# A change to a kernel

A Trainium2 kernel in raw Bass. Each change is traced through the code before it is run; then its result is given, and at the end why.

## The inputs

The reference program's inputs, by name, type and shape:

~~~text
dense_ctx: float32 [1024, 16]
ids: int32 [1024, 39]
tbl_0: float32 [12500, 16]
tbl_1: float32 [12500, 16]
tbl_2: float32 [125000, 16]
tbl_3: float32 [12500, 16]
tbl_4: float32 [1000, 16]
tbl_5: float32 [1250, 16]
tbl_6: float32 [1250, 16]
tbl_7: float32 [12500, 16]
tbl_8: float32 [1250, 16]
tbl_9: float32 [12500, 16]
tbl_10: float32 [125000, 16]
tbl_11: float32 [125000, 16]
tbl_12: float32 [12500, 16]
tbl_13: float32 [1000, 16]
tbl_14: float32 [125000, 16]
tbl_15: float32 [125000, 16]
tbl_16: float32 [125000, 16]
tbl_17: float32 [1000, 16]
tbl_18: float32 [125000, 16]
tbl_19: float32 [1250, 16]
tbl_20: float32 [1250, 16]
tbl_21: float32 [12500, 16]
tbl_22: float32 [1000, 16]
tbl_23: float32 [1000, 16]
tbl_24: float32 [1000, 16]
tbl_25: float32 [1000, 16]
tbl_26: float32 [12500, 16]
tbl_27: float32 [125000, 16]
tbl_28: float32 [1250, 16]
tbl_29: float32 [125000, 16]
tbl_30: float32 [1000, 16]
tbl_31: float32 [1250, 16]
tbl_32: float32 [1000, 16]
tbl_33: float32 [12500, 16]
tbl_34: float32 [12500, 16]
tbl_35: float32 [12500, 16]
tbl_36: float32 [1250, 16]
tbl_37: float32 [1250, 16]
tbl_38: float32 [125000, 16]
W_top1: float32 [400, 512]
b_top1: float32 [512]
W_top2: float32 [512, 256]
b_top2: float32 [256]
W_top3: float32 [256, 1]
L0_rec_f0: float32 [1521, 128]
L0_rec_f1: float32 [4992, 128]
L0_rec_f2: float32 [4992, 128]
~~~

## The kernel

This version passes the check below. Parts that the changes do not touch are left out, as marked.

~~~python
import concourse.bass as bass
from concourse import mybir
from contextlib import ExitStack
FP32 = mybir.dt.float32
F32R = mybir.dt.float32r
I32 = mybir.dt.int32
ALU = mybir.AluOpType
ACT = mybir.ActivationFunctionType
AX = mybir.AxisListType
B, F, D, H = 1024, 39, 16, 128
N1, N2, ND = 512, 256, 16
P = 128
BLK_B = P // D
TILE_B = 4 * BLK_B
QUADS = B // P
TILES, BLOCKS = 4, 16
COLS = 4 * P
REP = 3
FX = F + 1
KPART = REP * F
SHIFTS = F // 2 + 1
PAIRK = (SHIFTS + REP - 1) // REP
LAST_ROWS = (SHIFTS - REP * (PAIRK - 1)) * F
XT_ROWS = 2 * F
X_STEP = XT_ROWS
X_LOADS, WIDE_STORES, DIAG_LOADS = 1, 3, BLK_B
PIECES = 10
A_PIECES = [0, 2, 4, 6, 8]
D_PIECES = [1, 3, 5, 7, 9]
D_OPS = sum(min(4, F - 4 * q) for q in D_PIECES)
PARTS = 4 * len(A_PIECES)
WARM_UP = 14
TREE = 3
BANKS = 5
S_PAIR = [3 + 4 * k for k in range(PAIRK)]
S_HIGH = [x + 1 for x in S_PAIR]
S_LOW = [x + 2 for x in S_PAIR]
S_SUM = [x + 7 for x in S_PAIR]
S_G = [2, 12, 22, 32]
S_G_FIRST = [2, 12, 22, 38]
# ... lines 41 to 47 left out
S_Y = 55
G_LAG = 3
Q_HALVE, Q_FINISH = 7, 8
FIELDS = 4
GATHERS = (F + FIELDS - 1) // FIELDS
WIDE = F + 20
S_X = [14, 20, 30, 20]
def rows_of(k):
    return KPART if k < PAIRK - 1 else LAST_ROWS
def cin_kernel(nc, t, out):
    ctx = ExitStack()
    with ctx:
        def sb(name, shape, dt=FP32):
            return ctx.enter_context(nc.sbuf_tensor(name, shape, dt))
        def bank(name):
            return ctx.enter_context(nc.psum_tensor(name, [P, 512], FP32))
        def sem(name):
            return ctx.enter_context(nc.semaphore(name))
# ... lines 66 to 68 left out
        w1_hi = sb("w1_hi", [P, F * H], F32R)
        w1_lo = sb("w1_lo", [P, F * H], F32R)
        w2 = sb("w2", [P, F, H])
        wt1 = sb("wt1", [P, 4, N1])
        wt2 = sb("wt2", [P, N1 // P, N2])
        wt3 = sb("wt3", [P, N2 // P])
        bt1 = sb("bt1", [P, N1 // P])
        bt2 = sb("bt2", [P, N2 // P])
        dense = sb("dense", [P, B])
        ids = sb("ids", [P, B // TILE_B, GATHERS], I32)
        first_row = sb("first_row", [P, GATHERS], I32)
        rows = [sb(f"rows{i}", [P, GATHERS], I32) for i in range(2)]
        emb = [sb(f"emb{i}", [P, GATHERS, D]) for i in range(2)]
        x_cols = [sb(f"x_cols{i}", [P, 4, FX]) for i in range(TILES)]
        x_rep = [sb(f"x_rep{i}", [KPART, COLS]) for i in range(2)]
        partners = [sb(f"partners{i}", [KPART, PAIRK, COLS]) for i in range(2)]
        pairs = [sb(f"pairs{i}", [KPART, COLS]) for i in range(2)]
# ... lines 86 to 92 left out
        x_diag = [sb(f"x_diag{i}", [P, 4, BLK_B, FX]) for i in range(2)]
        G = sb("G", [P, TILES, FX, TILE_B])
# ... lines 95 to 99 left out
        pieces = [bank(f"pieces{i}") for i in range(BANKS)]
        xbank = bank("xbank")
        cur1_bank = bank("cur1_bank")
        gbank = bank("gbank")
        h_sums = [xbank[:, m * P:(m + 1) * P] for m in range(N1 // P)]
        h1_last = [pieces[m][:, 0:P] for m in range(N1 // P)]
        h2_last = [pieces[4][:, m * P:(m + 1) * P] for m in range(N2 // P)]
        w0_raw = partners[1][:, 0:2, :].rearrange("p j c -> p (j c)")[:, 0:PAIRK * H].rearrange(
            "p (k m) -> p k m", m=H)
        w0_swapped = partners[1][:, 2:4, :].rearrange("p j c -> p (j c)")[:, 0:PAIRK * H].rearrange(
            "p (k m) -> p k m", m=H)
        w1_raw = [(parts[i][:, 0:n, :], slice(i * PARTS * H, (i * PARTS + n) * H))
                  for i, n in ((0, PARTS), (1, F - PARTS))]
        shift_rows = G[0:F].rearrange("p t f b -> p (t f b)")[:, 0:PAIRK * KPART].rearrange(
            "p (k r) -> p k r", r=KPART)
        x_wide = t["x_wide"]
        const_loaded = sem("const_loaded")
        w0_loaded = sem("w0_loaded")
        w1_loaded = sem("w1_loaded")
        top_loaded = sem("top_loaded")
        ids_loaded = sem("ids_loaded")
        first_row_loaded = sem("first_row_loaded")
        zeros_set = sem("zeros_set")
        w0_summed = sem("w0_summed")
        w0_hi_ready = sem("w0_hi_ready")
        w0_lo_ready = sem("w0_lo_ready")
        w1_hi_ready = sem("w1_hi_ready")
        w1_lo_ready = sem("w1_lo_ready")
        gathered = [sem(f"gathered{i}") for i in range(2)]
        rows_ready = sem("rows_ready")
        ones_set = sem("ones_set")
        x_rep_loaded = [sem(f"x_rep_loaded{i}") for i in range(2)]
        transposed = sem("transposed")
        x_cols_ready = sem("x_cols_ready")
        first_partners = sem("first_partners")
        wide_stored = sem("wide_stored")
        partners_loaded = [sem(f"partners_loaded{i}") for i in range(2)]
        pairs_ready = sem("pairs_ready")
        pairs_hi_ready = sem("pairs_hi_ready")
        pairs_lo_ready = sem("pairs_lo_ready")
        pairs_used = sem("pairs_used")
        cur1_hi_ready = sem("cur1_hi_ready")
# ... lines 142 to 150 left out
        diag_cleared = sem("diag_cleared")
# ... lines 152 to 163 left out
        block = ctx.enter_context(nc.Block())
        def wait(eng, s, value):
            if not isinstance(value, int) or value > 0:
                eng.wait_ge(s, value)
        def value(eng, v):
            if not isinstance(v, int):
                eng.compute_val(v)
            return v
        def over_quads(eng, quad):
            for u in range(QUADS):
                quad(u, u == 0, u == QUADS - 1)
        @block.sync
        def _(sp):
            sp.dma_start(ids[:], t["ids"]).then_inc(ids_loaded, 16)
            sp.dma_start(first_row[:], t["first_row"]).then_inc(first_row_loaded, 16)
            for part, cols in w1_raw:
                sp.dma_start(part, t["w1"][cols, :].rearrange("(f g) m -> g f m", g=H)).then_inc(w1_loaded, 16)
            sp.dma_start(ident[:], t["ident"]).then_inc(const_loaded, 16)
            sp.dma_start(shift_rows, t["shift_rows"]).then_inc(const_loaded, 16)
            whole = KPART * (PAIRK - 1)
            sp.dma_start(w0_raw[:, 0:PAIRK - 1, :],
                         t["w0"][0:whole, :].rearrange("(k p) m -> p k m", p=KPART)).then_inc(w0_loaded, 16)
            sp.dma_start(w0_raw[0:LAST_ROWS, PAIRK - 1, :], t["w0"][whole:, :]).then_inc(w0_loaded, 16)
            sp.dma_start(w0_swapped[F:KPART, 0, :], t["w0_swapped"][0:KPART - F, :]).then_inc(w0_loaded, 16)
            sp.dma_start(w0_swapped[:, 1:PAIRK - 1, :], t["w0_swapped"][KPART - F:whole - F, :].rearrange(
                "(k p) m -> p k m", p=KPART)).then_inc(w0_loaded, 16)
            sp.dma_start(w0_swapped[0:LAST_ROWS, PAIRK - 1, :], t["w0_swapped"][whole - F:, :]
                         ).then_inc(w0_loaded, 16)
            def store_tile(tile, i):
                gathers = value(sp, (tile - i % 2) * GATHERS * 8 + GATHERS * 16)
                flat = x_wide[bass.ds(tile, 1), :, :]
                src = emb[i % 2]
                sp.wait_ge(gathered[i % 2], gathers)
                whole = bass.AP(flat.tensor, flat.offset, [[D, P], [FIELDS * COLS, GATHERS], [1, D]])
                sp.dma_start(whole, src[:]).then_inc(wide_stored, 16)
                some = bass.AP(flat.tensor, flat.offset + (F + 1) * COLS, [[D, (FIELDS - 1) * TILE_B], [1, D]])
                sp.dma_start(some, src[TILE_B:P, 0, :]).then_inc(wide_stored, 16)
                more = bass.AP(flat.tensor, flat.offset + (F + FIELDS) * COLS, [[D, P], [FIELDS * COLS, 4], [1, D]])
                sp.dma_start(more, src[:, 1:5, :]).then_inc(wide_stored, 16)
            def load_x(tile, i):
                stored = value(sp, (tile + 1) * WIDE_STORES * 16)
                used, turned = value(sp, (tile - 1) * PAIRK), value(sp, tile - 1)
                wait(sp, pairs_ready, used)
                wait(sp, x_cols_ready, turned)
                sp.wait_ge(wide_stored, stored)
                first = x_wide[bass.ds(tile, 1), 0:F, :].rearrange("o r c -> (o r) c")
                for r in range(REP):
                    sp.dma_start(x_rep[i % 2][r * F:(r + 1) * F, :], first).then_inc(x_rep_loaded[i % 2], 16)
            def load_partners(tile, i):
                for r in range(REP):
                    steps = len(range(r, SHIFTS, REP))
                    first = x_wide[bass.ds(tile, 1), r:r + F, :].rearrange("o r c -> (o r) c")
                    src = bass.AP(first.tensor, first.offset, [[COLS, F], [REP * COLS, steps], [1, COLS]])
                    sp.dma_start(partners[i % 2][r * F:(r + 1) * F, 0:steps, :], src
                                 ).then_inc(partners_loaded[i % 2], 16)
            def load_diag(tile, i):
                turned, used = value(sp, tile + 1), value(sp, (tile - 1) * 4)
                sp.wait_ge(x_cols_ready, turned)
                wait(sp, g_ready, used)
                for b in range(BLK_B):
                    at = slice(b * D, (b + 1) * D)
                    sp.dma_start(x_diag[i % 2][at, :, b, :], x_cols[i][at]).then_inc(x_diag_loaded[i % 2], 16)
            store_tile(0, 0)
            load_x(0, 0)
            sp.dma_start(w2[:], t["w2"].rearrange("(f g) m -> g f m", g=H)).then_inc(top_loaded, 16)
            sp.dma_start(wt1[:], t["wt1"].rearrange("(k p) n -> p k n", p=P)).then_inc(top_loaded, 16)
            sp.dma_start(wt2[:], t["wt2"].rearrange("(k p) n -> p k n", p=P)).then_inc(top_loaded, 16)
            sp.dma_start(wt3[:], t["wt3"]).then_inc(top_loaded, 16)
            sp.dma_start(bt1[:], t["bt1"]).then_inc(top_loaded, 16)
            sp.dma_start(bt2[:], t["bt2"]).then_inc(top_loaded, 16)
            sp.dma_start(dense[:], t["dense"]).then_inc(top_loaded, 16)
            store_tile(1, 1)
            load_x(1, 1)
            sp.wait_ge(w0_lo_ready, 1)
            load_partners(1, 1)
            sp.wait_ge(diag_cleared, 2)
            load_diag(0, 0)
            def quad(u, first, last):
                for i in range(TILES):
                    tile, ahead = u * TILES + i, not (last and i >= TILES - 2)
                    if ahead:
                        store_tile(tile + 2, (i + 2) % TILES)
                        load_x(tile + 2, (i + 2) % TILES)
                        load_partners(tile + 2, (i + 2) % TILES)
                    if not (last and i == TILES - 1):
                        load_diag(tile + 1, (i + 1) % TILES)
            over_quads(sp, quad)
            sp.wait_ge(y_copied, QUADS)
            sp.dma_start(out, y).then_inc(out_stored, 16)
            sp.wait_ge(out_stored, 16)
        @block.gpsimd
        def _(pool):
            def find_rows(tile, i):
                wait(pool, gathered[i % 2], value(pool, (tile - i % 2) * GATHERS * 8))
                wait(pool, wide_stored, value(pool, (tile - 1) * WIDE_STORES * 16))
                pool.tensor_tensor(rows[i % 2][:], ids[:, bass.ds(tile, 1), :].rearrange("p o j -> p (o j)"),
                                   first_row[:], ALU.add).then_inc(rows_ready, 1)
                pool.wait_ge(rows_ready, value(pool, tile + 1))
            def gather(tile, i, j):
                pool.indirect_dma_start(
                    emb[i % 2][:, j, :], None, t["table"],
                    bass.IndirectOffsetOnAxis(ap=rows[i % 2][:, j:j + 1], axis=0)).then_inc(gathered[i % 2], 16)
            def add_parts(u, n):
                g, v, out4 = u * BLOCKS + n, parts[n % 2], tails[n % 2]
                pool.wait_ge(prod_done, (g + 1) * len(A_PIECES))
                pool.wait_ge(acc_done, (g + 1) * D_OPS)
                pool.tensor_tensor(v[:, 0:8], v[:, 0:8], v[:, 8:16], ALU.add).then_inc(tree_done, 1)
                pool.wait_ge(tree_done, g * TREE + 1)
                pool.tensor_tensor(v[:, 0:4], v[:, 0:4], v[:, 4:8], ALU.add).then_inc(tree_done, 1)
                wait(pool, cur2_ready, g - 1)
                pool.wait_ge(tree_done, g * TREE + 2)
                pool.tensor_tensor(out4[:], v[:, 0:4], v[:, 16:20], ALU.add).then_inc(tree_done, 1)
            pool.wait_ge(ids_loaded, 16)
            pool.wait_ge(first_row_loaded, 16)
            for tile in range(2):
                find_rows(tile, tile)
                for j in range(GATHERS):
                    gather(tile, tile, j)
                if tile == 0:
                    for i in range(2):
                        pool.memset(x_diag[i][:], 0.0).then_inc(diag_cleared, 1)
                    for i in range(TILES):
                        pool.memset(x_cols[i][:, :, F:FX], 1.0).then_inc(ones_set, 1)
            find_rows(2, 2)
            for j in range(GATHERS):
                gather(2, 2, j)
            find_rows(3, 3)
            def quad(u, first, last):
                for n in range(BLOCKS):
                    i, k = n // 4, n % 4
                    tile = u * TILES + i + 3
                    if not (last and i >= 1):
                        for j in range(GATHERS * k // 4, GATHERS * (k + 1) // 4):
                            gather(tile, i + 3, j)
                    if k == 3 and not last:
                        find_rows(tile + 1, i + 4)
                    if not (last and n == BLOCKS - 1):
                        add_parts(u, n)
            over_quads(pool, quad)
        @block.scalar
        def _(act):
            def weigh_piece(u, n, q):
                g, i = u * BLOCKS + n, A_PIECES.index(q)
                k = g * len(A_PIECES) + i
                if i == 0:
                    wait(act, tree_done, (g - 1) * TREE)
                    act.wait_ge(x_cols_ready, u * TILES + n // 4 + 1)
                act.wait_ge(l2a_ready, k + 1)
                src = pieces[(n * PIECES + q) % BANKS]
                for r in range(4):
# ... lines 314 to 317 left out
            def copy_x_cols(tile, i):
                act.wait_ge(transposed, tile + 1)
                wait(act, acc_done, (tile - 3) * 4 * D_OPS)
                if i >= 2:
                    wait(act, x_diag_loaded[i % 2], (tile - i) // 2 * 16 * DIAG_LOADS)
                else:
                    wait(act, x_diag_loaded[i % 2], (tile - i - 2) // 2 * 16 * DIAG_LOADS)
                src = xbank[:, 0:4 * X_STEP].rearrange("p (j f) -> p j f", f=X_STEP)
                nc.scalar.activation(x_cols[i][:, :, 0:F], src[:, :, 0:F], ACT.Copy).then_inc(x_cols_ready, 1)
            def take_pairs_high(tile, i, k):
                g, buf, rows = tile * PAIRK + k, (i * PAIRK + k) % 2, rows_of(k)
                act.wait_ge(pairs_ready, g + 1)
                wait(act, pairs_used, g - 1)
                nc.scalar.activation(pairs_hi[buf][0:rows, :], pairs[buf][0:rows, :], ACT.Copy
                                     ).then_inc(pairs_hi_ready, 1)
            def copy_cur1_hi(tile, i):
                act.wait_ge(pairs_used, (tile + 1) * PAIRK)
                wait(act, l2d_ready, (tile - 1) * 4 * len(D_PIECES))
                nc.scalar.activation(cur1_hi[i % 2][:], cur1_bank[:], ACT.Copy).then_inc(cur1_hi_ready, 1)
            def copy_g(u, n):
                g = u * BLOCKS + n
                act.wait_ge(g_ready, g + 1)
                if n == 0:
                    wait(act, l3_copied, u)
                dst = G[:, n // 4, :, (n % 4) * BLK_B:(n % 4 + 1) * BLK_B]
                nc.scalar.activation(dst, gbank[:, 0:FX * BLK_B].rearrange("p (b f) -> p f b", f=FX),
                                     ACT.Copy).then_inc(g_copied, 1)
            def copy_l3(u):
                act.wait_ge(l3_ready, u + 1)
                wait(act, y_ready, u)
                nc.scalar.activation(sum2.rearrange("p (t b) -> p t b", b=TILE_B), G[:, :, F, :], ACT.Copy)
                nc.scalar.activation(sum3, xbank[:, 0:P], ACT.Copy).then_inc(l3_copied, 1)
            def relu1(u, half, sums=h_sums):
                act.wait_ge(top_loaded, 7 * 16)
                act.wait_ge(h1_ready, u + 1)
                wait(act, h2_ready, u)
                for m in range(half * N1 // P // 2, (half + 1) * N1 // P // 2):
                    last = nc.scalar.activation(h1[:, m, :], sums[m], ACT.Relu,
                                                bias=bt1[:, m:m + 1])
                last.then_inc(h1_copied, 1)
            def relu2(u, sums=h_sums):
                act.wait_ge(h2_ready, u + 1)
                act.wait_ge(h1_ready, u + 1)
                for m in range(N2 // P):
                    last = nc.scalar.activation(h2[:, m, :], sums[m], ACT.Relu,
                                                bias=bt2[:, m:m + 1])
                last.then_inc(h2_copied, 1)
            def copy_y(u):
                act.wait_ge(y_ready, u + 1)
                nc.scalar.activation(sum1[0:1, bass.ds(u * P, P)], xbank[0:1, 0:P], ACT.Copy).then_inc(y_copied, 1)
            act.wait_ge(w1_loaded, 2 * 16)
            for part, cols in w1_raw:
                last = nc.scalar.activation(w1_hi[:, cols], part.rearrange("p f m -> p (f m)"), ACT.Copy)
            last.then_inc(w1_hi_ready, 1)
            act.wait_ge(w0_summed, 1)
            nc.scalar.activation(w0_hi[:, 0:PAIRK - 1, :], w0_raw[:, 0:PAIRK - 1, :], ACT.Copy)
            nc.scalar.activation(w0_hi[0:LAST_ROWS, PAIRK - 1, :], w0_raw[0:LAST_ROWS, PAIRK - 1, :], ACT.Copy
                                 ).then_inc(w0_hi_ready, 1)
            act.wait_ge(ones_set, TILES)
            copy_x_cols(0, 0)
            for k in range(PAIRK):
                take_pairs_high(0, 0, k)
            copy_cur1_hi(0, 0)
            act.wait_ge(w1_lo_ready, 1)
            def quad(u, first, last):
                for i in range(TILES):
                    tile, more = u * TILES + i, not (last and i == TILES - 1)
                    for s in range(4 * PIECES):
                        n, q = 4 * i + s // PIECES, s % PIECES
                        if q in A_PIECES:
                            weigh_piece(u, n, q)
                        if more and s in S_HIGH:
                            take_pairs_high(tile + 1, i + 1, S_HIGH.index(s))
                        if more and s == S_X[i] + 1:
                            copy_x_cols(tile + 1, (i + 1) % TILES)
                        if s - 1 in (S_G_FIRST if i == 0 else S_G):
                            if n >= G_LAG:
                                copy_g(u, n - G_LAG)
                            elif not first:
                                copy_g(u - 1, BLOCKS + n - G_LAG)
                        at = 4 * PIECES * i + s
                        if not first:
                            if at == S_L3_COPY:
                                copy_l3(u - 1)
                            if at in S_RELU1:
                                relu1(u - 1, S_RELU1.index(at))
                            if at == S_RELU2:
                                relu2(u - 1)
                            if at - 1 == S_Y:
                                copy_y(u - 1)
                        if more and s == S_SUM[-1] + 1:
                            copy_cur1_hi(tile + 1, i + 1)
# ... lines 410 to 419 left out
        def _(dve):
            def sum_piece(u, n, q):
                g, i = u * BLOCKS + n, D_PIECES.index(q)
                if i == 0:
                    dve.wait_ge(prod_done, g * len(A_PIECES) + 1)
                dve.wait_ge(l2d_ready, g * len(D_PIECES) + i + 1)
                src = pieces[(n * PIECES + q) % BANKS]
                for r in range(min(4, F - 4 * q)):
                    f, e = 4 * q + r, 4 * i + r
                    acc = parts[n % 2][:, r, :]
                    if i > 0 and r % 2 == 0:
                        dve.wait_ge(acc_done, g * D_OPS + min(e - 2, D_OPS))
                    nc.vector.scalar_tensor_tensor(acc, src[:, r * H:(r + 1) * H], x_cols[n // 4][:, n % 4, f:f + 1],
                                                   acc, ALU.mult, ALU.add).then_inc(acc_done, 1)
            def make_pairs(tile, i, k):
                g, buf, rows = tile * PAIRK + k, (i * PAIRK + k) % 2, rows_of(k)
                if k == 0:
                    dve.wait_ge(x_rep_loaded[i % 2], (tile - i % 2) * 8 * REP + 16 * REP)
                    dve.wait_ge(partners_loaded[i % 2], (tile - i % 2) * 8 * REP + i % 2 * 16 * REP)
                wait(dve, pairs_lo_ready, g - 1)
                nc.vector.tensor_tensor(pairs[buf][0:rows, :], partners[i % 2][0:rows, k, :], x_rep[i % 2][0:rows, :],
                                        ALU.mult).then_inc(pairs_ready, 1)
            def make_first_pairs(k):
                rows = rows_of(k)
                dve.wait_ge(x_rep_loaded[0], 16 * REP)
                dve.wait_ge(first_partners, k + 1)
                wait(dve, pairs_lo_ready, k - 1)
                nc.vector.tensor_tensor(pairs[k % 2][0:rows, :], pieces[k % BANKS][0:rows, :], x_rep[0][0:rows, :],
                                        ALU.mult).then_inc(pairs_ready, 1)
            def take_pairs_low(tile, i, k):
                g, buf, rows = tile * PAIRK + k, (i * PAIRK + k) % 2, rows_of(k)
                dve.wait_ge(pairs_hi_ready, g + 1)
                wait(dve, pairs_used, g - 1)
                nc.vector.tensor_tensor(pairs_lo[buf][0:rows, :], pairs[buf][0:rows, :],
                                        pairs_hi[buf][0:rows, :].bitcast(FP32), ALU.subtract
                                        ).then_inc(pairs_lo_ready, 1)
            def take_cur1(tile, col, i):
                dve.wait_ge(cur1_hi_ready, tile + 1)
                nc.vector.tensor_tensor(cur1_lo[i % 2][:], cur1_bank[:], cur1_hi[i % 2][:].bitcast(FP32),
                                        ALU.subtract).then_inc(cur1_lo_ready, 1)
                nc.vector.tensor_reduce(sum1[:, bass.ds(col, TILE_B)],
                                        cur1_bank[:].rearrange("p (b d) -> p b d", d=D), AX.X, ALU.add
                                        ).then_inc(sum1_ready, 1)
            def add_last_parts():
                g, v, out4 = QUADS * BLOCKS - 1, parts[(BLOCKS - 1) % 2], tails[(BLOCKS - 1) % 2]
                dve.wait_ge(prod_done, (g + 1) * len(A_PIECES))
                dve.wait_ge(acc_done, (g + 1) * D_OPS)
                nc.vector.tensor_tensor(v[:, 0:8], v[:, 0:8], v[:, 8:16], ALU.add).then_inc(tree_done, 1)
                dve.wait_ge(tree_done, g * TREE + 1)
                nc.vector.tensor_tensor(v[:, 0:4], v[:, 0:4], v[:, 4:8], ALU.add).then_inc(tree_done, 1)
                dve.wait_ge(cur2_ready, g - 1)
                dve.wait_ge(tree_done, g * TREE + 2)
                nc.vector.tensor_tensor(out4[:], v[:, 0:4], v[:, 16:20], ALU.add).then_inc(tree_done, 1)
            def halve_tails(u, n):
                g, v = u * BLOCKS + n, tails[n % 2]
                dve.wait_ge(tree_done, (g + 1) * TREE)
                nc.vector.tensor_tensor(v[:, 0:2], v[:, 0:2], v[:, 2:4], ALU.add).then_inc(halved, 1)
            def finish_cur2(u, n):
                g, v = u * BLOCKS + n, tails[n % 2]
                wait(dve, g_ready, g - 1)
                dve.wait_ge(halved, g + 1)
                nc.vector.tensor_tensor(cur2[n % 2][:], v[:, 0], v[:, 1], ALU.add).then_inc(cur2_ready, 1)
            nc.vector.memset(w0_swapped[0:F, 0, :], 0.0).then_inc(zeros_set, 1)
            dve.wait_ge(w0_loaded, 5 * 16)
            dve.wait_ge(zeros_set, 1)
            for rows, ks in ((KPART, slice(0, PAIRK - 1)), (LAST_ROWS, slice(PAIRK - 1, PAIRK))):
                last = nc.vector.tensor_tensor(w0_raw[0:rows, ks, :], w0_raw[0:rows, ks, :], w0_swapped[0:rows, ks, :],
                                               ALU.add)
            last.then_inc(w0_summed, 1)
            dve.wait_ge(w0_hi_ready, 1)
            for rows, ks in ((KPART, slice(0, PAIRK - 1)), (LAST_ROWS, slice(PAIRK - 1, PAIRK))):
                last = nc.vector.tensor_tensor(w0_lo[0:rows, ks, :], w0_raw[0:rows, ks, :],
                                               w0_hi[0:rows, ks, :].bitcast(FP32), ALU.subtract)
            last.then_inc(w0_lo_ready, 1)
            dve.wait_ge(w1_hi_ready, 1)
            for part, cols in w1_raw:
                last = nc.vector.tensor_tensor(w1_lo[:, cols], part.rearrange("p f m -> p (f m)"),
                                               w1_hi[:, cols].bitcast(FP32), ALU.subtract)
            last.then_inc(w1_lo_ready, 1)
            make_first_pairs(0)
            for k in range(1, PAIRK):
                make_first_pairs(k)
                take_pairs_low(0, 0, k - 1)
            take_pairs_low(0, 0, PAIRK - 1)
            take_cur1(0, 0, 0)
            def quad(u, first, last):
                for i in range(TILES):
                    tile, more = u * TILES + i, not (last and i == TILES - 1)
                    for s in range(4 * PIECES):
                        n, q = 4 * i + s // PIECES, s % PIECES
                        if q in D_PIECES:
                            sum_piece(u, n, q)
                        if q in (Q_HALVE, Q_FINISH):
                            step = halve_tails if q == Q_HALVE else finish_cur2
                            if n >= 2:
                                step(u, n - 2)
                            elif not first:
                                step(u - 1, BLOCKS + n - 2)
                        if more and s in S_PAIR:
                            make_pairs(tile + 1, i + 1, S_PAIR.index(s))
                        if more and s in S_LOW:
                            take_pairs_low(tile + 1, i + 1, S_LOW.index(s))
                        if more and s == S_SUM[-1] + 2:
                            take_cur1(tile + 1, (tile + 1) * TILE_B, i + 1)
# ... lines 524 to 530 left out
        def _(pe):
            def transpose_x(tile, i, first=True):
                pe.wait_ge(x_rep_loaded[i % 2], (tile - i % 2) * 8 * REP + 16 * REP)
                wait(pe, x_cols_ready, tile)
                if i == 2 and not first:
                    pe.wait_ge(y_copied, (tile - i) // TILES)
                for j in range(4):
                    last = nc.tensor.transpose(xbank[:, j * X_STEP:(j + 1) * X_STEP],
                                               x_rep[i % 2][0:XT_ROWS, j * P:(j + 1) * P], ident[0:XT_ROWS, 0:XT_ROWS])
                last.then_inc(transposed, 1)
            def shift_first(k):
                if k == 0:
                    pe.wait_ge(x_rep_loaded[0], 16 * REP)
                wait(pe, pairs_ready, k - BANKS + 1)
                nc.tensor.matmul(pieces[k % BANKS][0:rows_of(k), :], shift_rows[:, k, 0:rows_of(k)], x_rep[0][0:F, :],
                                 start=True, stop=True).then_inc(first_partners, 1)
            def sum_pairs(tile, i, k):
                g, buf, rows = tile * PAIRK + k, (i * PAIRK + k) % 2, rows_of(k)
                pe.wait_ge(pairs_lo_ready, g + 1)
                if k == 0:
                    wait(pe, cur1_lo_ready, tile)
                    wait(pe, sum1_ready, tile)
                hi, lo = pairs_hi[buf][0:rows, :], pairs_lo[buf][0:rows, :]
                nc.tensor.matmul(cur1_bank[:], w0_hi[0:rows, k, :], hi, start=k == 0, stop=False)
                nc.tensor.matmul(cur1_bank[:], w0_lo[0:rows, k, :], hi, start=False, stop=False)
                nc.tensor.matmul(cur1_bank[:], w0_hi[0:rows, k, :], lo, start=False, stop=k == PAIRK - 1
                                 ).then_inc(pairs_used, 1)
            def layer2_piece(u, n, q):
# ... lines 559 to 561 left out
                if back in D_PIECES:
                    wait(pe, acc_done, g * D_OPS + min(4 * (D_PIECES.index(back) + 1), D_OPS))
                else:
                    wait(pe, prod_done, g * len(A_PIECES) + A_PIECES.index(back) + 1)
                lo, hi = cur1_lo[n // 4 % 2], cur1_hi[n // 4 % 2]
                cols = slice(n % 4 * P, (n % 4 + 1) * P)
# ... lines 568 to 572 left out
            def make_g(u, n):
                g = u * BLOCKS + n
                pe.wait_ge(cur2_ready, g + 1)
                if n % 4 == 0:
                    tile = u * TILES + n // 4
                    pe.wait_ge(x_diag_loaded[n // 4 % 2], (tile - n // 4 % 2) * 8 * DIAG_LOADS + 16 * DIAG_LOADS)
                wait(pe, g_copied, g)
                nc.tensor.matmul(gbank[:, 0:FX * BLK_B], cur2[n % 2][:], x_diag[n // 4 % 2][:, n % 4].rearrange("p b f -> p (b f)"),
                                 start=True, stop=True).then_inc(g_ready, 1)
            def layer3(u, step, tiles):
                if step == 0:
                    pe.wait_ge(top_loaded, 7 * 16)
                    pe.wait_ge(g_copied, (u + 1) * BLOCKS)
                    pe.wait_ge(x_cols_ready, tiles)
                for f in range(step * L3_STEP, (step + 1) * L3_STEP):
                    last = nc.tensor.matmul(xbank[:, 0:P], w2[:, f, :], G[:, :, f, :], start=f == 0, stop=f == F - 1)
                if step == F // L3_STEP - 1:
                    last.then_inc(l3_ready, 1)
            def top1_early(u, m, sums):
                dst, ms = sums[m], slice(m * P, (m + 1) * P)
                if m == 0:
                    pe.wait_ge(sum1_ready, (u + 1) * TILES)
                nc.tensor.matmul(dst, wt1[:, 0, ms], sum1[:, bass.ds(u * P, P)], start=True, stop=False)
                nc.tensor.matmul(dst, wt1[:, 3, ms], dense[:, bass.ds(u * P, P)], start=False, stop=False)
            def top1_late(u, m, sums):
                dst, ms = sums[m], slice(m * P, (m + 1) * P)
                nc.tensor.matmul(dst, wt1[:, 1, ms], sum2, start=False, stop=False)
                last = nc.tensor.matmul(dst, wt1[:, 2, ms], sum3, start=False, stop=True)
                if m == N1 // P - 1:
                    last.then_inc(h1_ready, 1)
            def top2(u, m, sums=h_sums):
                pe.wait_ge(h1_copied, (u + 1) * 2)
                for k in range(N1 // P):
                    last = nc.tensor.matmul(sums[m], wt2[:, k, m * P:(m + 1) * P], h1[:, k, :],
                                            start=k == 0, stop=k == N1 // P - 1)
                if m == N2 // P - 1:
                    last.then_inc(h2_ready, 1)
            def top3(u):
                pe.wait_ge(h2_copied, u + 1)
                for k in range(N2 // P):
                    last = nc.tensor.matmul(xbank[0:1, 0:P], wt3[:, k:k + 1], h2[:, k, :], start=k == 0,
                                            stop=k == N2 // P - 1)
                last.then_inc(y_ready, 1)
            def warm_up(count, bank):
                for _ in range(count):
                    nc.tensor.matmul(bank[:], w1_hi[:, 0:P], w1_hi[:, 0:512], start=True, stop=True)
            pe.wait_ge(w1_hi_ready, 1)
            pe.wait_ge(gathered[0], GATHERS * 16)
            warm_up(WARM_UP, pieces[0])
            pe.wait_ge(const_loaded, 2 * 16)
            ahead = BANKS
            for k in range(ahead):
                shift_first(k)
                if k == 1:
                    transpose_x(0, 0)
            pe.wait_ge(w0_hi_ready, 1)
            pe.wait_ge(w0_lo_ready, 1)
            for k in range(PAIRK):
                sum_pairs(0, 0, k)
                if k + ahead < PAIRK:
                    shift_first(k + ahead)
            warm_up(6, pieces[4])
            pe.wait_ge(w1_hi_ready, 1)
            pe.wait_ge(w1_lo_ready, 1)
            def quad(u, first, last):
                for i in range(TILES):
                    tile, more = u * TILES + i, not (last and i == TILES - 1)
                    pe.wait_ge(cur1_hi_ready, tile + 1)
                    pe.wait_ge(cur1_lo_ready, tile + 1)
                    for s in range(4 * PIECES):
                        n, q = 4 * i + s // PIECES, s % PIECES
                        layer2_piece(u, n, q)
                        if more and s == S_X[i]:
                            transpose_x(tile + 1, (i + 1) % TILES, first)
                        if more and s in S_SUM:
                            sum_pairs(tile + 1, i + 1, S_SUM.index(s))
                        if s in (S_G_FIRST if i == 0 else S_G):
                            if n >= G_LAG:
                                make_g(u, n - G_LAG)
                            elif not first:
                                make_g(u - 1, BLOCKS + n - G_LAG)
                        at = 4 * PIECES * i + s
                        if not first:
                            if at in S_L3:
                                layer3(u - 1, S_L3.index(at), u * TILES + 2)
                            if at in S_H1:
                                if at == S_H1[0]:
                                    pe.wait_ge(l3_copied, u)
                                top1_early(u - 1, S_H1.index(at), h_sums)
                                top1_late(u - 1, S_H1.index(at), h_sums)
                            if at in S_H2:
                                top2(u - 1, S_H2.index(at))
                            if at == S_Y:
                                top3(u - 1)
            over_quads(pe, quad)
            u = QUADS - 1
            pe.wait_ge(cur1_lo_ready, QUADS * TILES)
            pe.wait_ge(sum1_ready, QUADS * TILES)
            warm_up(4, cur1_bank)
            make_g(u, BLOCKS - 3)
            warm_up(4, cur1_bank)
            make_g(u, BLOCKS - 2)
            pe.wait_ge(acc_done, QUADS * BLOCKS * D_OPS)
            pe.wait_ge(prod_done, QUADS * BLOCKS * len(A_PIECES))
            for m in range(N1 // P):
                top1_early(u, m, h1_last)
# ... lines 679 to 688 left out
def kernel(**inputs):
# ... lines 690 to 694 left out
    rows = np.concatenate([i * F + (i + s) % F for s in range(SHIFTS)])
# ... lines 696 to 700 left out
    ids = by_field.reshape(B // TILE_B, TILE_B, GATHERS, FIELDS).transpose(3, 1, 0, 2).reshape(P, B // TILE_B, GATHERS)
    first_row = np.repeat(begins[field].reshape(GATHERS, FIELDS).T, TILE_B, axis=0)
    wt1 = np.zeros((4 * P, N1), np.float32)
    wt1[0:3 * P + ND] = np.asarray(inputs["W_top1"])
    dense = np.zeros((P, B), np.float32)
    dense[0:ND] = np.asarray(inputs["dense_ctx"]).T
    k, row = np.arange(PAIRK)[:, None], np.arange(KPART)[None, :]
    source = (row % F + REP * k + row // F) % F
    shift_rows = (np.arange(F)[:, None, None] == source).astype(np.float32)
    def by_partition(v):
        return np.ascontiguousarray(np.asarray(v).reshape(-1, P).T)
    arrays = {
        "ids": np.ascontiguousarray(ids), "first_row": np.ascontiguousarray(first_row),
        "w0": w0[rows], "w0_swapped": w0[swapped],
        "w1": np.asarray(inputs["L0_rec_f1"]), "w2": np.asarray(inputs["L0_rec_f2"]),
        "wt1": wt1, "bt1": by_partition(inputs["b_top1"]),
        "wt2": np.asarray(inputs["W_top2"]), "bt2": by_partition(inputs["b_top2"]),
        "wt3": by_partition(inputs["W_top3"]),
# ... lines 719 to 723 left out
    t = {k: nc.dram_tensor(f"in_{k}", v.shape, mybir.dt.from_np(v.dtype), kind="ExternalInput").ap()
         for k, v in arrays.items()}
    t["x_wide"] = nc.dram_tensor("x_wide", (B // TILE_B, WIDE, COLS), FP32, kind="Internal").ap()
    out = nc.dram_tensor("out", (1, B), FP32, kind="ExternalOutput").ap()
# ... lines 728 to 731 left out
~~~

## The check

Each version is built for the chip and then run in the instruction-level simulator with its race detector on. The run must end, and the outputs must be finite and agree with the reference within bounds. A version can fail by a data race, a semaphore race, a deadlock, NaN or inf, wrong values, a read of memory that it has not written, or a refusal by the build. The simulator fills memory that was never written with NaN and refuses most reads of bytes that still belong to an earlier tile.

## Change 1, to the kernel above

~~~diff
--- before.py
+++ after.py
@@ -23,7 +23,7 @@
 LAST_ROWS = (SHIFTS - REP * (PAIRK - 1)) * F
 XT_ROWS = 2 * F
 X_STEP = XT_ROWS
-X_LOADS, WIDE_STORES, DIAG_LOADS = 1, 3, BLK_B
+X_LOADS, WIDE_STORES, DIAG_LOADS = 1, 2, BLK_B
 PIECES = 10
 A_PIECES = [0, 2, 4, 6, 8]
 D_PIECES = [1, 3, 5, 7, 9]
@@ -110,12 +110,13 @@
             "p (k m) -> p k m", m=H)
         w1_raw = [(parts[i][:, 0:n, :], slice(i * PARTS * H, (i * PARTS + n) * H))
                   for i, n in ((0, PARTS), (1, F - PARTS))]
-        shift_rows = G[0:F].rearrange("p t f b -> p (t f b)")[:, 0:PAIRK * KPART].rearrange(
+        shift_rows = G[0:KPART].rearrange("p t f b -> p (t f b)")[:, 0:PAIRK * KPART].rearrange(
             "p (k r) -> p k r", r=KPART)
+        first_banks = pieces + [gbank]
         x_wide = t["x_wide"]
         const_loaded = sem("const_loaded")
         w0_loaded = sem("w0_loaded")
-        w1_loaded = sem("w1_loaded")
+        w1_loaded = [sem(f"w1_loaded{i}") for i in range(2)]
         top_loaded = sem("top_loaded")
         ids_loaded = sem("ids_loaded")
         first_row_loaded = sem("first_row_loaded")
@@ -132,6 +133,7 @@
         transposed = sem("transposed")
         x_cols_ready = sem("x_cols_ready")
         first_partners = sem("first_partners")
+        rows_stored = sem("rows_stored")
         wide_stored = sem("wide_stored")
         partners_loaded = [sem(f"partners_loaded{i}") for i in range(2)]
         pairs_ready = sem("pairs_ready")
@@ -176,10 +178,7 @@
         def _(sp):
             sp.dma_start(ids[:], t["ids"]).then_inc(ids_loaded, 16)
             sp.dma_start(first_row[:], t["first_row"]).then_inc(first_row_loaded, 16)
-            for part, cols in w1_raw:
-                sp.dma_start(part, t["w1"][cols, :].rearrange("(f g) m -> g f m", g=H)).then_inc(w1_loaded, 16)
             sp.dma_start(ident[:], t["ident"]).then_inc(const_loaded, 16)
-            sp.dma_start(shift_rows, t["shift_rows"]).then_inc(const_loaded, 16)
             whole = KPART * (PAIRK - 1)
             sp.dma_start(w0_raw[:, 0:PAIRK - 1, :],
                          t["w0"][0:whole, :].rearrange("(k p) m -> p k m", p=KPART)).then_inc(w0_loaded, 16)
@@ -189,27 +188,29 @@
                 "(k p) m -> p k m", p=KPART)).then_inc(w0_loaded, 16)
             sp.dma_start(w0_swapped[0:LAST_ROWS, PAIRK - 1, :], t["w0_swapped"][whole - F:, :]
                          ).then_inc(w0_loaded, 16)
+            for (part, cols), loaded in zip(w1_raw, w1_loaded):
+                sp.dma_start(part, t["w1"][cols, :].rearrange("(f g) m -> g f m", g=H)).then_inc(loaded, 16)
+            sp.dma_start(shift_rows, t["shift_rows"]).then_inc(const_loaded, 16)
             def store_tile(tile, i):
                 gathers = value(sp, (tile - i % 2) * GATHERS * 8 + GATHERS * 16)
                 flat = x_wide[bass.ds(tile, 1), :, :]
                 src = emb[i % 2]
                 sp.wait_ge(gathered[i % 2], gathers)
                 whole = bass.AP(flat.tensor, flat.offset, [[D, P], [FIELDS * COLS, GATHERS], [1, D]])
-                sp.dma_start(whole, src[:]).then_inc(wide_stored, 16)
+                sp.dma_start(whole, src[:]).then_inc(rows_stored, 16)
                 some = bass.AP(flat.tensor, flat.offset + (F + 1) * COLS, [[D, (FIELDS - 1) * TILE_B], [1, D]])
                 sp.dma_start(some, src[TILE_B:P, 0, :]).then_inc(wide_stored, 16)
                 more = bass.AP(flat.tensor, flat.offset + (F + FIELDS) * COLS, [[D, P], [FIELDS * COLS, 4], [1, D]])
                 sp.dma_start(more, src[:, 1:5, :]).then_inc(wide_stored, 16)
             def load_x(tile, i):
-                stored = value(sp, (tile + 1) * WIDE_STORES * 16)
-                used, turned = value(sp, (tile - 1) * PAIRK), value(sp, tile - 1)
-                wait(sp, pairs_ready, used)
-                wait(sp, x_cols_ready, turned)
-                sp.wait_ge(wide_stored, stored)
+                wait(sp, pairs_ready, (tile - 1) * PAIRK)
+                wait(sp, x_cols_ready, tile - 1)
+                sp.wait_ge(rows_stored, (tile + 1) * 16)
                 first = x_wide[bass.ds(tile, 1), 0:F, :].rearrange("o r c -> (o r) c")
                 for r in range(REP):
                     sp.dma_start(x_rep[i % 2][r * F:(r + 1) * F, :], first).then_inc(x_rep_loaded[i % 2], 16)
             def load_partners(tile, i):
+                sp.wait_ge(wide_stored, (tile + 1) * WIDE_STORES * 16)
                 for r in range(REP):
                     steps = len(range(r, SHIFTS, REP))
                     first = x_wide[bass.ds(tile, 1), r:r + F, :].rearrange("o r c -> (o r) c")
@@ -225,13 +226,6 @@
                     sp.dma_start(x_diag[i % 2][at, :, b, :], x_cols[i][at]).then_inc(x_diag_loaded[i % 2], 16)
             store_tile(0, 0)
             load_x(0, 0)
-            sp.dma_start(w2[:], t["w2"].rearrange("(f g) m -> g f m", g=H)).then_inc(top_loaded, 16)
-            sp.dma_start(wt1[:], t["wt1"].rearrange("(k p) n -> p k n", p=P)).then_inc(top_loaded, 16)
-            sp.dma_start(wt2[:], t["wt2"].rearrange("(k p) n -> p k n", p=P)).then_inc(top_loaded, 16)
-            sp.dma_start(wt3[:], t["wt3"]).then_inc(top_loaded, 16)
-            sp.dma_start(bt1[:], t["bt1"]).then_inc(top_loaded, 16)
-            sp.dma_start(bt2[:], t["bt2"]).then_inc(top_loaded, 16)
-            sp.dma_start(dense[:], t["dense"]).then_inc(top_loaded, 16)
             store_tile(1, 1)
             load_x(1, 1)
             sp.wait_ge(w0_lo_ready, 1)
@@ -247,6 +241,16 @@
                         load_partners(tile + 2, (i + 2) % TILES)
                     if not (last and i == TILES - 1):
                         load_diag(tile + 1, (i + 1) % TILES)
+                    if first and i == 0:
+                        load_top()
+            def load_top():
+                sp.dma_start(w2[:], t["w2"].rearrange("(f g) m -> g f m", g=H)).then_inc(top_loaded, 16)
+                sp.dma_start(wt1[:], t["wt1"].rearrange("(k p) n -> p k n", p=P)).then_inc(top_loaded, 16)
+                sp.dma_start(wt2[:], t["wt2"].rearrange("(k p) n -> p k n", p=P)).then_inc(top_loaded, 16)
+                sp.dma_start(wt3[:], t["wt3"]).then_inc(top_loaded, 16)
+                sp.dma_start(bt1[:], t["bt1"]).then_inc(top_loaded, 16)
+                sp.dma_start(bt2[:], t["bt2"]).then_inc(top_loaded, 16)
+                sp.dma_start(dense[:], t["dense"]).then_inc(top_loaded, 16)
             over_quads(sp, quad)
             sp.wait_ge(y_copied, QUADS)
             sp.dma_start(out, y).then_inc(out_stored, 16)
@@ -255,7 +259,8 @@
         def _(pool):
             def find_rows(tile, i):
                 wait(pool, gathered[i % 2], value(pool, (tile - i % 2) * GATHERS * 8))
-                wait(pool, wide_stored, value(pool, (tile - 1) * WIDE_STORES * 16))
+                wait(pool, rows_stored, (tile - 1) * 16)
+                wait(pool, wide_stored, (tile - 1) * WIDE_STORES * 16)
                 pool.tensor_tensor(rows[i % 2][:], ids[:, bass.ds(tile, 1), :].rearrange("p o j -> p (o j)"),
                                    first_row[:], ALU.add).then_inc(rows_ready, 1)
                 pool.wait_ge(rows_ready, value(pool, tile + 1))
@@ -273,17 +278,16 @@
                 wait(pool, cur2_ready, g - 1)
                 pool.wait_ge(tree_done, g * TREE + 2)
                 pool.tensor_tensor(out4[:], v[:, 0:4], v[:, 16:20], ALU.add).then_inc(tree_done, 1)
+            for i in range(TILES):
+                pool.memset(x_cols[i][:, :, F:FX], 1.0).then_inc(ones_set, 1)
             pool.wait_ge(ids_loaded, 16)
             pool.wait_ge(first_row_loaded, 16)
             for tile in range(2):
                 find_rows(tile, tile)
                 for j in range(GATHERS):
                     gather(tile, tile, j)
-                if tile == 0:
-                    for i in range(2):
-                        pool.memset(x_diag[i][:], 0.0).then_inc(diag_cleared, 1)
-                    for i in range(TILES):
-                        pool.memset(x_cols[i][:, :, F:FX], 1.0).then_inc(ones_set, 1)
+            for i in range(2):
+                pool.memset(x_diag[i][:], 0.0).then_inc(diag_cleared, 1)
             find_rows(2, 2)
             for j in range(GATHERS):
                 gather(2, 2, j)
@@ -365,20 +369,20 @@
             def copy_y(u):
                 act.wait_ge(y_ready, u + 1)
                 nc.scalar.activation(sum1[0:1, bass.ds(u * P, P)], xbank[0:1, 0:P], ACT.Copy).then_inc(y_copied, 1)
-            act.wait_ge(w1_loaded, 2 * 16)
-            for part, cols in w1_raw:
-                last = nc.scalar.activation(w1_hi[:, cols], part.rearrange("p f m -> p (f m)"), ACT.Copy)
-            last.then_inc(w1_hi_ready, 1)
             act.wait_ge(w0_summed, 1)
             nc.scalar.activation(w0_hi[:, 0:PAIRK - 1, :], w0_raw[:, 0:PAIRK - 1, :], ACT.Copy)
             nc.scalar.activation(w0_hi[0:LAST_ROWS, PAIRK - 1, :], w0_raw[0:LAST_ROWS, PAIRK - 1, :], ACT.Copy
                                  ).then_inc(w0_hi_ready, 1)
+            for (part, cols), loaded in zip(w1_raw, w1_loaded):
+                act.wait_ge(loaded, 16)
+                nc.scalar.activation(w1_hi[:, cols], part.rearrange("p f m -> p (f m)"), ACT.Copy
+                                     ).then_inc(w1_hi_ready, 1)
             act.wait_ge(ones_set, TILES)
             copy_x_cols(0, 0)
             for k in range(PAIRK):
                 take_pairs_high(0, 0, k)
             copy_cur1_hi(0, 0)
-            act.wait_ge(w1_lo_ready, 1)
+            act.wait_ge(w1_lo_ready, 2)
             def quad(u, first, last):
                 for i in range(TILES):
                     tile, more = u * TILES + i, not (last and i == TILES - 1)
@@ -444,7 +448,8 @@
                 dve.wait_ge(x_rep_loaded[0], 16 * REP)
                 dve.wait_ge(first_partners, k + 1)
                 wait(dve, pairs_lo_ready, k - 1)
-                nc.vector.tensor_tensor(pairs[k % 2][0:rows, :], pieces[k % BANKS][0:rows, :], x_rep[0][0:rows, :],
+                nc.vector.tensor_tensor(pairs[k % 2][0:rows, :], first_banks[k % len(first_banks)][0:rows, :],
+                                        x_rep[0][0:rows, :],
                                         ALU.mult).then_inc(pairs_ready, 1)
             def take_pairs_low(tile, i, k):
                 g, buf, rows = tile * PAIRK + k, (i * PAIRK + k) % 2, rows_of(k)
@@ -491,11 +496,10 @@
                 last = nc.vector.tensor_tensor(w0_lo[0:rows, ks, :], w0_raw[0:rows, ks, :],
                                                w0_hi[0:rows, ks, :].bitcast(FP32), ALU.subtract)
             last.then_inc(w0_lo_ready, 1)
-            dve.wait_ge(w1_hi_ready, 1)
-            for part, cols in w1_raw:
-                last = nc.vector.tensor_tensor(w1_lo[:, cols], part.rearrange("p f m -> p (f m)"),
-                                               w1_hi[:, cols].bitcast(FP32), ALU.subtract)
-            last.then_inc(w1_lo_ready, 1)
+            for n, (part, cols) in enumerate(w1_raw):
+                dve.wait_ge(w1_hi_ready, n + 1)
+                nc.vector.tensor_tensor(w1_lo[:, cols], part.rearrange("p f m -> p (f m)"),
+                                        w1_hi[:, cols].bitcast(FP32), ALU.subtract).then_inc(w1_lo_ready, 1)
             make_first_pairs(0)
             for k in range(1, PAIRK):
                 make_first_pairs(k)
@@ -541,9 +545,9 @@
             def shift_first(k):
                 if k == 0:
                     pe.wait_ge(x_rep_loaded[0], 16 * REP)
-                wait(pe, pairs_ready, k - BANKS + 1)
-                nc.tensor.matmul(pieces[k % BANKS][0:rows_of(k), :], shift_rows[:, k, 0:rows_of(k)], x_rep[0][0:F, :],
-                                 start=True, stop=True).then_inc(first_partners, 1)
+                wait(pe, pairs_ready, k - len(first_banks) + 1)
+                nc.tensor.matmul(first_banks[k % len(first_banks)][0:rows_of(k), :], shift_rows[:, k, 0:rows_of(k)],
+                                 x_rep[0][:], start=True, stop=True).then_inc(first_partners, 1)
             def sum_pairs(tile, i, k):
                 g, buf, rows = tile * PAIRK + k, (i * PAIRK + k) % 2, rows_of(k)
                 pe.wait_ge(pairs_lo_ready, g + 1)
@@ -620,8 +624,7 @@
             pe.wait_ge(gathered[0], GATHERS * 16)
             warm_up(WARM_UP, pieces[0])
             pe.wait_ge(const_loaded, 2 * 16)
-            ahead = BANKS
-            for k in range(ahead):
+            for k in range(PAIRK):
                 shift_first(k)
                 if k == 1:
                     transpose_x(0, 0)
@@ -629,11 +632,9 @@
             pe.wait_ge(w0_lo_ready, 1)
             for k in range(PAIRK):
                 sum_pairs(0, 0, k)
-                if k + ahead < PAIRK:
-                    shift_first(k + ahead)
+            pe.wait_ge(w1_hi_ready, 2)
+            pe.wait_ge(w1_lo_ready, 2)
             warm_up(6, pieces[4])
-            pe.wait_ge(w1_hi_ready, 1)
-            pe.wait_ge(w1_lo_ready, 1)
             def quad(u, first, last):
                 for i in range(TILES):
                     tile, more = u * TILES + i, not (last and i == TILES - 1)
@@ -706,7 +707,8 @@
     dense[0:ND] = np.asarray(inputs["dense_ctx"]).T
     k, row = np.arange(PAIRK)[:, None], np.arange(KPART)[None, :]
     source = (row % F + REP * k + row // F) % F
-    shift_rows = (np.arange(F)[:, None, None] == source).astype(np.float32)
+    shift_rows = np.zeros((KPART, PAIRK, KPART), np.float32)
+    shift_rows[0:F] = np.arange(F)[:, None, None] == source
     def by_partition(v):
         return np.ascontiguousarray(np.asarray(v).reshape(-1, P).T)
     arrays = {
~~~

### Trace

1. The diff in order.
   - `WIDE_STORES` 3 to 2.
   - `shift_rows` view on G widens from 39 to 117 partitions; `first_banks = pieces + [gbank]`, 6 banks.
   - `w1_loaded` becomes two semaphores; `rows_stored` is new.
   - SP: w1 and shift_rows loads move after the w0 loads.
   - `store_tile`: `whole` increments `rows_stored`; `some` and `more` keep `wide_stored`.
   - Of the store semaphores, `load_x` waits on `rows_stored` only; `load_partners` waits on `wide_stored`.
   - The seven top loads move into `load_top`, called in quad 0, i = 0.
   - `find_rows` waits on both store semaphores; memsets move on Pool.
   - ACT: w0_hi before w1_hi; w1_hi and w1_lo each count to 2.
   - DVE and PE: first pairs use `first_banks`; contraction is 117 rows; all `shift_first` calls precede `sum_pairs`; the host zero-pads `shift_rows`.

2. Shapes. SHIFTS = 20, PAIRK = 7, KPART = 117, LAST_ROWS = 78. G's row is 4·40·32 = 5120 elements and the view takes 7·117 = 819, so it fits. The array is (117, 7, 117), with `shift_rows[0:F]` assigned a (39, 7, 117) comparison. The matmul has lhsT [117, rows] and rhs `x_rep[0][:]` [117, 512]. Are rows 39..116 of `x_rep[0]` written first? `pe.wait_ge(x_rep_loaded[0], 16 * REP)` is 48, all three copies. Zero times finite data adds nothing, so values stand.

3. Overwriting G: `copy_g` waits on `g_ready`, which PE raises after its shift matmuls, themselves behind `const_loaded` 32. The wider load lands before any ACT write.

4. Six banks. k = 0..4 use pieces[0..4], k = 5 gbank, k = 6 pieces[0]. For k = 6, `wait(pe, pairs_ready, k - len(first_banks) + 1)` waits for 1, so DVE has read k = 0. The `warm_up(6, pieces[4])` and later `make_g` on gbank come after sum_pairs(6), which waited `pairs_lo_ready` 7; that follows every first pair through `pairs_hi_ready`. No bank is written while DVE reads it.

5. Does issuing all shifts first deadlock? k = 6 needs only pair 0. DVE makes pair 0 after `first_partners` 1 and w1_lo. Pair 2 needs low 0, which needs ACT's high 0, behind `copy_x_cols(0, 0)`; that needs `transposed` 1, issued after k = 1. Low 2 needs `pairs_used` 1, which PE reaches after k = 6. No cycle. ACT's new order needs `w0_summed`, which waits only for five w0 loads and the memset.

6. w1. PARTS = 20, so part 0 fills w1_hi columns 0..2559. The first warm-up reads columns 0..511 after `w1_hi_ready` 1, so those are written. ACT's part 1 writes other columns. Each half has its own load semaphore, and PE waits 2 and 2 before layer 2. The ACT and DVE counts each come from one engine, whose queue the Trainium skill's PSUM page calls strict FIFO.

7. Partners' data. `load_partners` reads rows up to 1 + 18 + 38 = 57. Rows 0..39 come from `whole`, 40..42 from `some`, 43..58 from `more`. For tile 1, SP has passed `rows_stored` 32 in `load_x(1, 1)` and then waits `wide_stored` 2·2·16 = 64: all four wide stores then issued. For tile 2 it is 96, six stores. These are full-count waits, and close.

8. `rows_stored` counting. Store 0, wait 16; store 1, wait 32; store 2, wait 48. SP never issues the next `whole` before the previous full count, so no threshold can be met by a later store.

9. Question: does the same hold for `wide_stored`? SP's sequence is `store_tile(0, 0)`, `load_x(0, 0)`, `store_tile(1, 1)`, `load_x(1, 1)`, then `load_partners(1, 1)`. `load_x(0, 0)` now waits only `sp.wait_ge(rows_stored, (tile + 1) * 16)`, that is 16. Previously its wait was `wide_stored` 48, covering all three tile-0 stores before any tile-1 store was issued.
   - `store_tile(1, 1)` waits `gathered[1]` 160 and issues two more wide stores, with tile 0's two possibly still in flight. Four DMAs, 64 increments, share `wide_stored`.
   - Pool's `find_rows(2, 2)` waits `(tile - 1) * WIDE_STORES * 16` = 32 on `wide_stored`, meaning tile 0's two stores.
   - Tile 1's gathers were issued by Pool before that wait, so nothing holds tile 1's stores back until Pool has passed it.
   Hence 32 can be made of some of tile 0's increments and some of tile 1's.

10. Does something else order them? The `rows_stored` 16 wait proves only `whole` of tile 0. Being on SP's one queue does not help: the Trainium skill's DMA page says completion is not FIFO per issuing engine, and that two DMAs in flight sharing one semaphore let a wait pass before the first has landed. The `some` store covers 96 partitions and `more` 128, each raising the semaphore separately. The wait `gathered[0]` 160 in `find_rows(2)` concerns the gathers that filled emb[0], not its readers. Nothing closes this.

11. Consequence. After that wait Pool issues `gather(2, 2, j)` into `emb[0]`. The `some` store reads `src[TILE_B:P, 0, :]` and `more` reads `src[:, 1:5, :]` of the same `emb[0]`. A wait satisfied by tile 1's increments leaves those reads unordered against the overwrite, so a data race follows from the semaphore fault. The ambiguous wait is met before that overwrite.

12. Later trips. `find_rows(3, 3)` waits 64; tile 2's stores are issued only after SP passed `wide_stored` 64 in `load_partners(1, 1)`, so that count is clean. In quads, `load_partners(tile + 2)` holds SP until every issued wide store has landed, so only the first trip is exposed.

13. Remaining places. `load_top` is defined before `over_quads(sp, quad)` runs, and its seven increments match the waits of 7·16. `x_diag` memsets still raise `diag_cleared` to 2 before `load_diag(0, 0)`. The `x_cols` column-39 memsets touch no gathered data. The layer2 and weigh lines partly left out do not bear on step 9.

14. Weighing. Shapes, banks, the pipeline order and w1 counts close. The exposed place is the threshold 32 on `wide_stored` in `find_rows(2, 2)`, reachable by increments of two tiles' stores on any schedule the code permits, because the removed wait in `load_x(0, 0)` was the only separator. The forecast is a semaphore race there, with the `emb[0]` data race behind it.

Verdict before the run: it fails with a semaphore race (chance of passing: 10 in 100).

### Result

The version failed with a semaphore race.

~~~text
SemaphoreRace: SP (I-73) increments semaphore 123:wide_stored from 32 to 48 and is not ordered after Pool (I-910)'s wait for it >= 32, which can be met by SP (I-65) (incremented it to 16), SP (I-66) (incremented it to 32) and also by SP (I-66) (incremented it to 32) and this update: on hardware the wait may pass after either.
~~~

## Trying a fix

Step 9 found this. SP I-65 and I-66 are tile 0's `some` and `more`, giving 16 and 32; I-73 is tile 1's `some`, giving 48. Pool I-910 is the wait for 32. SP must hold tile 1's stores until tile 0's two have landed.

~~~diff
--- before.py
+++ after.py
@@ -227,4 +227,5 @@
             store_tile(0, 0)
             load_x(0, 0)
+            sp.wait_ge(wide_stored, WIDE_STORES * 16)
             store_tile(1, 1)
             load_x(1, 1)
~~~

SP now issues I-73 only after both tile 0 increments, so the update to 48 is ordered after everything that Pool's wait for 32 counts, and the wait then covers both reads of `emb[0]`. The new wait needs only stores already issued, so it cannot deadlock. `load_x(0, 0)` still starts on `rows_stored` alone. Later tiles are held by `load_partners`. The remaining risk is a second fault in the reordered start or in left-out lines. Chance of passing: 88 in 100.

The patched version passed the check.

The run confirms that the message is gone and that no second fault shows in the simulator; the patched version was not run on a chip. The patch cures the fault: both of tile 0's wide stores land before `store_tile(1, 1)` starts. It holds back more than `some` and `more`: tile 1's `whole`, counted on `rows_stored`, loses that overlap too. A wait for the earlier tiles' wide stores inside `store_tile`, between `whole` and `some`, would keep it (not run).

## Why change 1 failed

The Trainium skill's DMA page gives the deciding rule: two DMAs in flight on one semaphore can fill each other's count. An increment that a wait did not count is safe if ordered after that wait or after the increments it counted. Before the change, the wait on `wide_stored` in `load_x(0, 0)` gave the second order. A chip could be harmed: `gather(2, 2, j)` may overwrite `emb[0]` while tile 0's stores read it (not run).

The trace in hindsight. The forecast was right. Steps 9 and 10 decided it. The counts 32, 48, 64 and 96 recount correctly. Step 14 overstates with "on any schedule the code permits": if both of tile 0's wide stores land before tile 1's add to the count, only they meet the wait; the mix is possible, not certain. The second fault of step 11, the overwrite of `emb[0]`, was not reported. The patched version lacks it, because Pool's 32 there proves both of tile 0's wide stores landed, and `rows_stored` 16 covers `whole`. No step of the argument rested on left-out lines.

To carry over. When a change moves or removes a wait on a DMA completion semaphore, check every remaining threshold on that semaphore: the wait may have been what kept the next tile's DMAs from being issued and counted towards it.
